# A change to a kernel

A Trainium2 kernel in raw Bass. Each change is traced through the code before it is run; then its result is given, and at the end why.

## The inputs

From the reference program:

~~~python
kernel_name = 'mk_flamingo_gated_d1_seqx_r4_2eb7bf'
~~~

The reference program's inputs, by name, type and shape:

~~~text
x: float32 [16, 256, 512]
ctx_2048: float32 [16, 256, 512]
g_xattn: float32 [1]
g_ffn: float32 [1]
L0_xattn_Wq: float32 [512, 2048]
L0_xattn_Wk: float32 [512, 2048]
L0_xattn_Wv: float32 [512, 2048]
L0_xattn_Wo: float32 [2048, 512]
L0_ffn_w_gate: float32 [2048, 512]
L0_ffn_w_up: float32 [2048, 512]
L0_ffn_w_down: float32 [512, 2048]
L0_ffn_ln_weight: float32 [2048]
~~~

## The kernel

This version passes the check below. Parts that the changes do not touch are left out, as marked.

~~~python
from contextlib import ExitStack
import numpy as np
import concourse.bass as bass
from concourse import mybir
F32 = mybir.dt.float32
F16 = mybir.dt.float16
BF16 = mybir.dt.bfloat16
I32 = mybir.dt.int32
U32 = mybir.dt.uint32
ALU = mybir.AluOpType
ACT = mybir.ActivationFunctionType
AX = mybir.AxisListType
ALL_MAX = bass.bass_isa.ReduceOp.max
ALL_ADD = bass.bass_isa.ReduceOp.add
P = 128
HI, LO = 0, 1
PAIRS = ((HI, HI), (HI, LO), (LO, HI))
LN_EPS, QUANT_EPS, RMS_EPS = 1e-5, 1e-5, 1e-6
QP = 127.0
MAGIC = 1.5 * 2.0 ** 23
EXP_BITS = 0x7F800000
# ... lines 22 to 29 stand in the diff
    HD = P
    NH = HD_ALL // HD
    NT = S // P
    KT = D // P
    Q = 4
    NQ = NH // Q
# ... lines 36 to 38 left out
    with ExitStack() as ctx:
        def sb(name, shape, dt):
            return ctx.enter_context(nc.sbuf_tensor(name, shape, dt))
        def sem(name):
            return ctx.enter_context(nc.semaphore(name))
        w_sb = {n: sb(f"w_{n}", [P, 2, KT * HD_ALL], F16) for n in "kqvo"}
        w_view = {n: w_sb[n][:, :, :].rearrange("p a (t n) -> p a t n", t=KT) for n in "kqv"}
        wo_view = w_sb["o"][:, :, :].rearrange("p a (h n) -> p a h n", h=NH)
        w_f32 = {n: w_sb[n][:, :, :].rearrange("p a n -> p (a n)").bitcast(F32) for n in "kqvo"}
# ... lines 48 to 54 stand in the diff
        resid = sb("resid", [P, NT, D], F32)
        split = sb("split", [P, NT, 2, D], F16)
        QK = sb("QK", [P, 2, 2, 2 * S], F16)
        Pf = sb("Pf", [P, 2, NT, S], F32)
# ... lines 59 to 64 stand in the diff
        wscl = sb("wscl", [P, 4], F32)
        gsb = sb("gsb", [P, 2], F32)
        kqk = sb("kqk", [P, 2], F32)
        cmax = sb("cmax", [P, 4], F32)
        bscl = sb("bscl", [P, 8], F32)
# ... lines 70 to 76 stand in the diff
        ssc = sb("ssc", [P, 2, NT], F32)
        rinv = sb("rinv", [P, 2, NT], F32)
# ... lines 79 to 86 stand in the diff
        gate_in, gate_tanh, konst_a, konst_done = sem("gate_in"), sem("gate_tanh"), sem("konst_a"), sem("konst_done")
        ident_zero, ident_done, power_done = sem("ident_zero"), sem("ident_done"), sem("power_done")
        x_in, c_in, resid_in, x1_out = sem("x_in"), sem("c_in"), sem("resid_in"), sem("x1_out")
        bn_done, mv_done, veps_done, rstd_done, rs_done = (sem(n) for n in ("bn_done", "mv_done", "veps_done", "rstd_done", "rs_done"))
        xn_done, split_hi, split_lo = sem("xn_done"), sem("split_hi"), sem("split_lo")
        cmax_done, call_done, cclip_done, cexp_done, cscl_done = (sem(n) for n in ("cmax_done", "call_done", "cclip_done", "cexp_done", "cscl_done"))
        nscl_done, bscl_done, oscl_done = sem("nscl_done"), sem("bscl_done"), sem("oscl_done")
        turned, turned_out = sem("turned"), sem("turned_out")
        qk_done, qk_hi, qk_lo = sem("qk_done"), sem("qk_hi"), sem("qk_lo")
        v_done, v_hi, v_lo = sem("v_done"), sem("v_hi"), sem("v_lo")
        s_done, mx_done, nb_done, exp_done = sem("s_done"), sem("mx_done"), sem("nb_done"), sem("exp_done")
        ssc_done, rinv_done, p_hi, p_lo = sem("ssc_done"), sem("rinv_done"), sem("p_hi"), sem("p_lo")
        pt_done, pt_out, pv_done, o_hi, o_lo = (sem(n) for n in ("pt_done", "pt_out", "pv_done", "o_hi", "o_lo"))
        y_done, y_out = sem("y_done"), sem("y_out")
        dve_passed, pool_passed = sem("dve_passed"), sem("pool_passed")
        block = ctx.enter_context(nc.Block())
        x_tiles = x.rearrange("b (t p) d -> b p t d", p=P)
        c_tiles = ctxt.rearrange("b (t p) d -> b p t d", p=P)
# ... lines 105 to 113 stand in the diff
        def wait(e, s, v):
            if not isinstance(v, int) or v > 0:
                e.wait_ge(s, v)
        def run(e, head_step, finish):
            def quad(b, k, first_quad=False, last=False):
                for i in range(Q):
                    n = b * NH + k * Q + i
                    head_step(n, b, k, i, first_quad, (not last or first_is_zero(k)))
            def first_is_zero(k):
                return isinstance(k, int) and k == 0
# ... lines 124 to 133 stand in the diff
            finish()
        NALL = NB * NH
        def back(k, i, by):
            if isinstance(k, int) and k == 0:
                return (i - by) % NH
# ... lines 139 to 148 stand in the diff
                sp.dma_start(resid[:, :, :], x_tiles[b]).then_inc(resid_in, 16)
# ... lines 150 to 190 stand in the diff
            def ctxt_max(b):
# ... lines 192 to 209 stand in the diff
                for t in range(NT):
                    wait(act, xn_done, NT * b + t + 1)
                    wait(act, turned, 2 * NT * b - NT + t + 1)
                    nc.scalar.activation(split[:, t, HI, :], xraw[:, t, :], ACT.Copy).then_inc(split_hi, 1)
            def split_c(b):
                for t in range(NT):
                    wait(act, cscl_done, b + 1)
                    wait(act, turned, 2 * NT * b + t + 1)
                    nc.scalar.activation(split[:, t, HI, :], craw[:, t, :], ACT.Copy, scale=cmax[:, 3:4]).then_inc(split_hi, 1)
            def v_unit(u, group):
# ... lines 220 to 246 stand in the diff
                for t in range(NT):
                    last = nc.scalar.activation(Pf[:, i % 2, t, :], Sp[i % 2][:, t * S:(t + 1) * S], ACT.Exp,
                                                bias=nb_[:, i % 2, t:t + 1], scale=bscl[:, 0:1],
                                                accum_out=ssum[:, i % 2, t:t + 1])
                last.then_inc(exp_done, 1)
            def pt_copy(n):
                wait(act, pt_done, n + 1)
                wait(act, pv_done, n)
                nc.scalar.activation(PT[:, :, :, :].rearrange("p a t q -> p (a t q)"), PTp16[:, :], ACT.Copy).then_inc(pt_out, 1)
            def qk_high(n, i):
                wait(act, qk_done, n + 1)
                wait(act, s_done, n - 1)
                nc.scalar.activation(QK[:, i % 2, HI, :], QKp[i % 2][:, :], ACT.Copy, scale=PROJ_SCALE).then_inc(qk_hi, 1)
            def o_high(n, h):
                wait(act, pv_done, n + 1)
                nc.scalar.activation(OT[:, bass.ds(h, 1), HI, :].rearrange("p a q -> p (a q)"), Op[:, 0:S], ACT.Copy,
                                     scale=1.0 / PROB_SCALE).then_inc(o_hi, 1)
            def head_step(n, b, k, i, first_quad, with_v):
                live = lambda lag: not first_quad or i >= lag
                quad0 = isinstance(k, int)
                last_batch = isinstance(b, int) and b == NB - 1
                if i > 0:
                    qk_high(n - 1, i - 1)
# ... lines 270 to 289 stand in the diff
                    o_high(n - 4, NH - 4 + lag)
                    if lag < 2:
                        softmax(n - 2, n % 2)
                    if lag < 3:
# ... lines 294 to 296 left out
        def _(dve):
            def x_stats(b):
                wait(dve, x_in, 16 * (b + 1))
                for t in range(NT):
                    nc.vector.bn_stats(bn[:, t, :], xraw[:, t, :]).then_inc(bn_done, 1)
                for t in range(NT):
                    wait_apart(dve, bn_done, NT * b + t + 1, dve_passed)
                    nc.vector.bn_aggr(mv[:, t, :], bn[:, t, :]).then_inc(mv_done, 1)
                for t in range(NT):
                    wait(dve, mv_done, NT * b + t + 1)
                    nc.vector.tensor_scalar_add(mv[:, t, 1:2], mv[:, t, 1:2], LN_EPS).then_inc(veps_done, 1)
            def norm_x(b):
                for t in range(NT):
                    wait(dve, rstd_done, NT * b + t + 1)
                    nc.vector.tensor_scalar_mul(rstd[:, t, 1:2], rstd[:, t, 0:1], LN_SCALE).then_inc(rs_done, 1)
                for t in range(NT):
# ... lines 313 to 322 stand in the diff
                nc.vector.tensor_scalar(scl.bitcast(I32), exp2.bitcast(I32), -1.0, float((254 + TOP) << 23),
                                        ALU.mult, ALU.add).then_inc(s_done_, 1)
            def ctxt_max(b):
                wait(dve, c_in, 16 * (b + 1))
                nc.vector.tensor_reduce(cmax[:, 0:1], craw[:, :, :], AX.XY, ALU.max, apply_absolute_value=True).then_inc(cmax_done, 1)
            def ctxt_scale(b):
                power_of_two(cmax[:, 1:2], bscl[:, 6:7], cmax[:, 2:3], cmax[:, 3:4],
                             (call_done, cclip_done, cexp_done, cscl_done), b + 1)
            def next_scales(b):
                wait(dve, konst_done, 2)
                wait(dve, cexp_done, b + 1)
                wait(dve, bscl_done, 2 * b)
                nc.vector.tensor_scalar(bscl[:, 3:4], cmax[:, 2:3], kqk[:, 0:1], None, ALU.mult).then_inc(nscl_done, 1)
                nc.vector.tensor_scalar(bscl[:, 5:6], cmax[:, 2:3], kqk[:, 1:2], None, ALU.mult).then_inc(nscl_done, 1)
# ... lines 337 to 340 left out
            def split_c_low(b):
                for t in range(NT):
                    wait(dve, split_hi, 2 * NT * b + NT + t + 1)
                    nc.vector.scalar_tensor_tensor(split[:, t, LO, :], craw[:, t, :], cmax[:, 3:4], split[:, t, HI, :],
                                                   ALU.mult, ALU.subtract).then_inc(split_lo, 1)
            def turn_out(b, which):
                for t in range(NT):
                    wait(dve, turned, 2 * NT * b + which * NT + t + 1)
                    par = b % 2
                    dst = xcT[:, bass.ds(par, 1), which, :, :, t * P:(t + 1) * P].rearrange("p o a k q -> p (o a k) q")
                    nc.vector.tensor_copy(dst, MISC[t][:, :].bitcast(F16).rearrange("p (a q) -> p a q", q=P)).then_inc(turned_out, 1)
            def v_low(u, group):
# ... lines 353 to 389 stand in the diff
            norm_x(0)
            ctxt_scale(0)
# ... lines 392 to 408 stand in the diff
                wait(dve, mx_done, n + 1)
                nc.vector.tensor_scalar(nb_[:, i % 2, :], mx[:, i % 2, :], bscl[:, 1:2], None, ALU.mult).then_inc(nb_done, 1)
            def probabilities(n, i):
                wait(dve, exp_done, n + 1)
# ... lines 413 to 421 left out
                for t in range(NT):
                    last = nc.vector.scalar_tensor_tensor(Ps[:, i % 2, LO, t, :], Pf[:, i % 2, t, :], rinv[:, i % 2, t:t + 1],
                                                          Ps[:, i % 2, HI, t, :], ALU.mult, ALU.subtract)
                last.then_inc(p_lo, 1)
            def qk_low(n, i):
                wait(dve, qk_hi, n + 1)
                nc.vector.scalar_tensor_tensor(QK[:, i % 2, LO, :], QKp[i % 2][:, :], PROJ_SCALE, QK[:, i % 2, HI, :],
                                               ALU.mult, ALU.subtract).then_inc(qk_lo, 1)
            def o_low(n, h):
                wait(dve, o_hi, n + 1)
                at = lambda part: OT[:, bass.ds(h, 1), part, :].rearrange("p a q -> p (a q)")
                nc.vector.scalar_tensor_tensor(at(LO), Op[:, 0:S], 1.0 / PROB_SCALE, at(HI), ALU.mult, ALU.subtract).then_inc(o_lo, 1)
            def output(b):
                wait(dve, resid_in, 16 * (b + 1))
                for t in range(NT):
                    wait(dve, y_done, NT * b + t + 1)
                    nc.vector.scalar_tensor_tensor(resid[:, t, :], MISC[t][:, :], bscl[:, 2:3], resid[:, t, :],
                                                   ALU.mult, ALU.add).then_inc(y_out, 1)
# ... lines 440 to 445 stand in the diff
                if live(4):
                    o_low(n - 4, back(k, i, 4))
                if live(2):
                    probabilities(n - 2, i)
                if live(1):
                    if quad0 and i == 1:
# ... lines 452 to 482 stand in the diff
                    o_low(n - 4, NH - 4 + lag)
                    if lag < 2:
                        probabilities(n - 2, n % 2)
                    if lag < 1:
                        row_max(n - 1, (n - 1) % 2)
                output(NB - 1)
# ... lines 489 to 508 stand in the diff
                for kt in range(KT):
                    for pw, pm in PAIRS:
                        last = nc.tensor.matmul(
                            QKp[i % 2][:, side * S:(side + 1) * S],
                            w[:, pw, kt, bass.ds(h * P, P)],
                            xcT[:, bass.ds(par, 1), side, pm, kt, :].rearrange("p a q -> p (a q)"),
                            start=(kt == 0 and (pw, pm) == PAIRS[0]), stop=(kt == KT - 1 and (pw, pm) == PAIRS[-1]))
                return last
            def v_tiles(u, b, group, tenant):
# ... lines 518 to 536 left out
            def turn_probs(n, i):
                wait(pe, p_lo, n + 1)
                wait(pe, pt_out, n)
                for part in (HI, LO):
                    for kt in range(NT):
                        for t in range(NT):
                            at = (part * NT + kt) * S + t * P
                            last = nc.tensor.transpose(PTp16[:, at:at + P], Ps[:, i % 2, part, t, kt * P:(kt + 1) * P], ident[:, :])
                last.then_inc(pt_done, 1)
            def values(n, h):
                wait(pe, pt_out, n + 1)
                wait(pe, o_lo, n)
                for kt in range(NT):
                    for pv, pp in PAIRS:
                        last = nc.tensor.matmul(Op[:, 0:S], V[:, pv, kt, bass.ds(h * P, P)], PT[:, pp, kt, :],
# ... lines 552 to 558 stand in the diff
                    for h in range(NH):
                        for po, pw in PAIRS:
                            last = nc.tensor.matmul(MISC[t][:, :], OT[:, h, po, t * P:(t + 1) * P], wo_view[:, pw, h, :],
# ... lines 562 to 571 stand in the diff
                quad0 = isinstance(k, int)
                last_batch = isinstance(b, int) and b == NB - 1
# ... lines 574 to 601 stand in the diff
                    turn_probs(n - 3, (n - 3) % 2)
                    if lag < 1:
                        scores(n - 1, (n - 1) % 2)
                    values(n - 3, NH - 3 + lag)
                output(NB - 1, (v_lo, NT * (NB * NQ - 1)))
            run(pe, head_step, finish)
def feed_forward(nc, x1, gate, w_gate, w_up, w_down, ln_weight, out):
    T, D = x1.shape
# ... lines 610 to 612 left out
    CH = 512
    NC = I // CH
    GROUP = 8
    XS = 6
    assert (KD, NC, KI) == (4, 4, 16) and TILES % 2 == 0
    with ExitStack() as ctx:
        def sb(name, shape, dt):
            return ctx.enter_context(nc.sbuf_tensor(name, shape, dt))
        def sem(name):
            return ctx.enter_context(nc.semaphore(name))
# ... lines 623 to 636 left out
        junk = sb("junk", [P, 2, CH], BF16)
        hq = sb("hq", [P, 2, I], BF16)
        hT = sb("hT", [P, KI, P], BF16)
        ident = sb("identb", [P, P], BF16)
        cst = sb("cst", [P, 3], F32)
        xdq = sb("xdq", [P, 2, 2], F32)
        gsb = sb("gsb2", [P, 2], F32)
# ... lines 644 to 652 left out
        wsum_done, wpart_done, wtot_done, wmean_done, winv_done, wdq_done = (sem(n) for n in (
# ... lines 654 to 661 left out
        h_turned, hT_done, y_done, y_out, stored = (sem(n) for n in ("h_turned", "hT_done", "fy_done", "fy_out", "stored"))
        block = ctx.enter_context(nc.Block())
        w_dram = [w_gate.rearrange("(t p) n -> p t n", p=P), w_up.rearrange("(t p) n -> p t n", p=P),
# ... lines 665 to 671 left out
        def wait(e, s, v):
            if not isinstance(v, int) or v > 0:
                e.wait_ge(s, v)
# ... lines 675 to 732 left out
                nc.gpsimd.tensor_tensor(xst[:, i, 8:9], xst[:, i, 15:16], cst[:, 1:2], ALU.pow).then_inc(xs_done["rstd"], 1)
# ... lines 734 to 741 left out
                nc.gpsimd.tensor_tensor(hst[:, i, 10:11], hst[:, i, 9:10], cst[:, 1:2], ALU.pow).then_inc(hs_done["rstd"], 1)
# ... lines 743 to 837 left out
        def _(dve):
            def weight_stats(j):
                dve.wait_ge(nat_in[j], 16)
                nc.vector.tensor_reduce(wsum[:, j, :], nat[:, j % 2, :].rearrange("p (a n) -> p a n", a=KI), AX.X, ALU.add,
                                        apply_absolute_value=True).then_inc(wsum_done, 1)
                dve.wait_ge(wsum_done, j + 1)
                nc.vector.tensor_reduce(wst[:, j, 0:1], wsum[:, j, :], AX.X, ALU.add).then_inc(wpart_done, 1)
            def weight_scale(j):
                dve.wait_ge(wtot_done, j + 1)
                nc.vector.tensor_scalar(wst[:, j, 2:3], wst[:, j, 1:2], 1.0 / (I * D), QUANT_EPS, ALU.mult, ALU.max).then_inc(wmean_done, 1)
                dve.wait_ge(wmean_done, j + 1)
                nc.vector.reciprocal(wst[:, j, 3:4], wst[:, j, 2:3]).then_inc(winv_done, 1)
                if j == 2:
                    dve.wait_ge(gate_tanh, 1)
                    nc.vector.tensor_scalar(wst[:, j, 4:5], wst[:, j, 2:3], gsb[:, 1:2], 1.0 / QP, ALU.mult, ALU.mult).then_inc(wdq_done, 1)
                else:
                    nc.vector.tensor_scalar_mul(wst[:, j, 4:5], wst[:, j, 2:3], 1.0 / QP).then_inc(wdq_done, 1)
# ... lines 855 to 865 left out
            def x_stats(t, i):
                S_ = xs_done
                col = lambda a: xst[:, i, a:a + 1]
                slot = x1t[:, bass.ds(t % XS, 1), :].rearrange("p a d -> p (a d)")
                wait(dve, x1_in, 16 * (t + 1))
                nc.vector.bn_stats(xst[:, i, 0:6], slot).then_inc(S_["bn"], 1)
# ... lines 872 to 893 left out
                nc.vector.tensor_scalar(col(12), col(11), col(8), QP, ALU.mult, ALU.mult).then_inc(S_["scale"], 1)
# ... lines 895 to 931 left out
                nc.vector.tensor_scalar(col(14), col(13), col(10), QP, ALU.mult, ALU.mult).then_inc(S_["scale"], 1)
# ... lines 933 to 1062 left out
def program(nc, x, ctxt, g_xattn, g_ffn, wq, wk, wv, wo, w_gate, w_up, w_down, ln_weight, out):
    NB, S, D = x.shape
# ... lines 1065 to 1082 left out
~~~

## The check

Each version is built for the chip and then run in the instruction-level simulator with its race detector on. The run must end, and the outputs must be finite and agree with the reference within bounds. A version can fail by a data race, a semaphore race, a deadlock, NaN or inf, wrong values, a read of memory that it has not written, or a refusal by the build. The simulator fills memory that was never written with NaN and refuses most reads of bytes that still belong to an earlier tile. The race detector takes semaphore waits and drains, with what follows from them, as order. Queue order serves between TensorE's matmuls and transposes, except in the row-tile case below; on another engine it does not order a compute instruction's write after an earlier compute instruction's read, whatever the distance. It also counts as data races, when nothing orders them, two engines on one PSUM bank and 32-partition quadrant, reads included; two matmuls from different row tiles of one tiling mode into one bank and quadrant; and two Pool instructions in which different Q7 cores both read or both write the same 16 partitions, the cores being counted from each operand's start partition. A wait on an engine's compute instruction covers its earlier compute instructions. Most reads of SBUF or PSUM bytes last written under another tensor's name are refused, padding included.

## Change 1, to the kernel above

~~~diff
--- before.py
+++ after.py
@@ -22,8 +22,10 @@
 TOP = 14
 LN_SCALE = 2.0 ** 11
 PROJ_SCALE = 2.0 ** -24
+V_SCALE = 2.0 ** -19
 PROB_SCALE = 2.0 ** 14
 TINY = 1e-30
+NORM_FLOOR = 2.0 ** -50
 def attention(nc, x, ctxt, gate, wq, wk, wv, wo, x1):
     NB, S, D = x.shape
     HD_ALL = wq.shape[1]
@@ -48,7 +50,7 @@
         VO = sb("VO", [P, 2, 2 * NT * HD_ALL], F16)
         V = VO[:, 0, :].rearrange("p (a t n) -> p a t n", a=2, t=NT)
         OT = VO[:, 1, :].rearrange("p (h a q) -> p h a q", h=NH, a=2)
-        vo_f32 = VO[:, :, :].rearrange("p a n -> p (a n)").bitcast(F32)
+        OT_f32 = VO[:, 1, :].bitcast(F32)
         xcT = sb("xcT", [P, 2, 2, 2, KT, S], F16)
         xraw = sb("xraw", [P, NT, D], F32)
         craw = sb("craw", [P, NT, D], F32)
@@ -59,6 +61,7 @@
         Ps = sb("Ps", [P, 2, 2, NT, S], F16)
         PT = sb("PT", [P, 2, NT, S], F16)
         ident = sb("ident", [P, P], F16)
+        wpart = sb("wpart", [P, 4, 4], F32)
         wmax = sb("wmax", [P, 4], F32)
         wall = sb("wall", [P, 4], F32)
         wexp = sb("wexp", [P, 4], F32)
@@ -70,7 +73,7 @@
         bn = sb("bn", [P, NT, 6], F32)
         mv = sb("mv", [P, NT, 2], F32)
         rstd = sb("rstd", [P, NT, 2], F32)
-        power = sb("power", [P, 1], F32)
+        power = sb("power", [P, 2], F32)
         mx = sb("mx", [P, 2, NT], F32)
         nb_ = sb("nb_", [P, 2, NT], F32)
         ssum = sb("ssum", [P, 2, NT], F32)
@@ -79,8 +82,10 @@
         ps = [ctx.enter_context(nc.psum_tensor(f"ps{i}", [P, 512], F32)) for i in range(8)]
         QKp, Sp, PTp, Op, MISC = ps[0:2], ps[2:4], ps[4], ps[5], ps[6:8]
         PTp16 = PTp[:, :].bitcast(F16)
-        w_in = {n: sem(f"w_in_{n}") for n in "kqvo"}
-        wo_half_in = sem("wo_half_in")
+        w_in = {n: [sem(f"w_in_{n}{c}") for c in range(4)] for n in "vkq"}
+        wo_in = [sem(f"wo_in{slot}") for slot in range(2)]
+        wpart_done, wsq_done, wtot_done = sem("wpart_done"), sem("wsq_done"), sem("wtot_done")
+        wo_scaled, wo_hi, wo_lo = sem("wo_scaled"), sem("wo_hi"), sem("wo_lo")
         wmax_done, wall_done, wscl_done = sem("wmax_done"), sem("wall_done"), sem("wscl_done")
         wclip_done, wexp_done = sem("wclip_done"), sem("wexp_done")
         whi_done, wlo_done = sem("whi_done"), sem("wlo_done")
@@ -105,9 +110,17 @@
         x1_tiles = x1.rearrange("b (t p) d -> b p t d", p=P)
         w_dram = {n: w.rearrange("(t p) n -> p t n", p=P) for n, w in (("k", wk), ("q", wq), ("v", wv))}
         wo_dram = wo.rearrange("(h p) n -> p h n", p=P)
-        w_stage = {"k": w_f32["o"], "v": w_f32["q"], "q": vo_f32, "o": w_f32["o"]}
-        ORDER = "kvqo"
-        HALF = NH // 2
+        ORDER = "vkqo"
+        CHUNKS, CW = 4, KT * 512
+        STAGE = {"v": "o", "k": "q", "q": "o"}
+        def staged(n, c):
+            return w_f32[STAGE[n]][:, c * CW:(c + 1) * CW].rearrange("p (t n) -> p t n", t=KT)
+        def split_of(n, part, c):
+            return w_view[n][:, part, :, c * 512:(c + 1) * 512]
+        def wo_slot(s):
+            return OT_f32[:, (s % 2) * CW:(s % 2 + 1) * CW]
+        def wo_split(part, c):
+            return w_sb["o"][:, part, c * CW:(c + 1) * CW]
         def wait_apart(e, s, v, passed):
             wait(e, s, v)
             e.sem_inc(passed, 1)
@@ -124,10 +137,13 @@
             quad(0, 0, first_quad=True)
             with e.Fori(1, NQ) as k:
                 quad(0, k)
-            with e.Fori(1, NB - 1) as b:
+            with e.Fori(1, NB - 2) as b:
                 quad(b, 0)
                 with e.Fori(1, NQ) as k:
                     quad(b, k)
+            quad(NB - 2, 0)
+            with e.Fori(1, NQ) as k:
+                quad(NB - 2, k)
             quad(NB - 1, 0, last=True)
             with e.Fori(1, NQ) as k:
                 quad(NB - 1, k, last=True)
@@ -139,10 +155,13 @@
             return k * Q + (i - by)
         @block.sync
         def _(sp):
-            def load_raw(b):
+            def load_x(b):
+                wait(sp, split_lo, 2 * NT * b - NT)
+                wait(sp, split_hi, 2 * NT * b - NT)
+                sp.dma_start(xraw[:, :, :], x_tiles[b]).then_inc(x_in, 16)
+            def load_c(b):
                 wait(sp, split_lo, 2 * NT * b)
                 wait(sp, split_hi, 2 * NT * b)
-                sp.dma_start(xraw[:, :, :], x_tiles[b]).then_inc(x_in, 16)
                 sp.dma_start(craw[:, :, :], c_tiles[b]).then_inc(c_in, 16)
             def load_resid(b):
                 wait(sp, x1_out, 16 * b)
@@ -150,41 +169,54 @@
             def store_x1(b):
                 wait(sp, y_out, NT * (b + 1))
                 sp.dma_start(x1_tiles[b], resid[:, :, :]).then_inc(x1_out, 16)
+            def load_weight(n):
+                for c in range(CHUNKS):
+                    if n == "q":
+                        sp.wait_ge(whi_done, c + 1)
+                        sp.wait_ge(wlo_done, c + 1)
+                    sp.dma_start(staged(n, c), w_dram[n][:, :, c * 512:(c + 1) * 512]).then_inc(w_in[n][c], 16)
+            load_x(0)
+            load_c(0)
             sp.dma_start(gsb[:, 0:1], gate.rearrange("(a n) -> a n", a=1).to_broadcast([P, 1])).then_inc(gate_in, 16)
-            load_raw(0)
-            for n in ORDER[:3]:
-                sp.dma_start(w_stage[n].rearrange("p (t n) -> p t n", t=KT), w_dram[n]).then_inc(w_in[n], 16)
-            load_resid(0)
-            sp.wait_ge(whi_done, 1)
-            sp.wait_ge(wlo_done, 1)
-            sp.dma_start(w_stage["o"].rearrange("p (h n) -> p h n", h=NH), wo_dram).then_inc(w_in["o"], 16)
-            for half in range(2):
-                sp.wait_ge(whi_done, 3 + half)
-                sp.wait_ge(wlo_done, 3 + half)
-                sp.wait_ge(wmax_done, 4)
-                sp.dma_start(vo_f32[:, 4096:8192].rearrange("p (h n) -> p h n", h=HALF),
-                             wo_dram[:, half * HALF:(half + 1) * HALF, :]).then_inc(wo_half_in, 16)
-            load_raw(1)
-            with sp.Fori(1, NB - 1) as b:
-                load_raw(b + 1)
+            for n in "vkq":
+                load_weight(n)
+            load_x(1)
+            for s in range(2 * CHUNKS):
+                if 2 <= s < 6:
+                    sp.wait_ge(wsq_done, CHUNKS + s - 1)
+                elif s >= 6:
+                    sp.wait_ge(wo_lo, s - 5)
+                c = s % CHUNKS
+                sp.dma_start(wo_slot(s).rearrange("p (h n) -> p h n", h=Q), wo_dram[:, c * Q:(c + 1) * Q, :]).then_inc(wo_in[s % 2], 16)
+                if s == 3:
+                    load_c(1)
+                    load_resid(0)
+            load_x(2)
+            load_c(2)
+            with sp.Fori(1, NB - 2) as b:
+                load_x(b + 2)
+                load_c(b + 2)
                 store_x1(b - 1)
                 load_resid(b)
-            store_x1(NB - 2)
-            load_resid(NB - 1)
+            for b in (NB - 2, NB - 1):
+                store_x1(b - 1)
+                load_resid(b)
             store_x1(NB - 1)
             sp.wait_ge(x1_out, 16 * NB)
         @block.gpsimd
         def _(pool):
             nc.gpsimd.memset(ident[:, :], 0.0).then_inc(ident_zero, 1)
-            nc.gpsimd.memset(power[:, :], -0.5).then_inc(power_done, 1)
+            nc.gpsimd.memset(power[:, 0:1], -0.5).then_inc(power_done, 1)
+            nc.gpsimd.memset(power[:, 1:2], 0.5).then_inc(power_done, 1)
             pool.wait_ge(ident_zero, 1)
             nc.gpsimd.affine_select(out=ident[:, :], in_=ident[:, :], compare_op=ALU.not_equal, fill=1.0, base=0,
                                     pattern=[[-1, P]], channel_multiplier=1).then_inc(ident_done, 1)
-            pool.wait_ge(power_done, 1)
-            def normalise(b):
+            pool.wait_ge(power_done, 2)
+            def x_rstd(b):
                 for t in range(NT):
                     wait(pool, veps_done, NT * b + t + 1)
-                    nc.gpsimd.tensor_tensor(rstd[:, t, 0:1], mv[:, t, 1:2], power[:, :], ALU.pow).then_inc(rstd_done, 1)
+                    nc.gpsimd.tensor_tensor(rstd[:, t, 0:1], mv[:, t, 1:2], power[:, 0:1], ALU.pow).then_inc(rstd_done, 1)
+            def split_x_low(b):
                 for t in range(NT):
                     wait(pool, split_hi, 2 * NT * b + t + 1)
                     nc.gpsimd.tensor_tensor(split[:, t, LO, :], xraw[:, t, :], split[:, t, HI, :], ALU.subtract).then_inc(split_lo, 1)
@@ -192,18 +224,38 @@
                 wait(pool, cexp_done, b)
                 wait_apart(pool, cmax_done, b + 1, pool_passed)
                 nc.gpsimd.partition_all_reduce(cmax[:, 1:2], cmax[:, 0:1], P, ALL_MAX).then_inc(call_done, 1)
-            def weight_max(j):
+            def weight_bound(j):
                 pool.wait_ge(wmax_done, j + 1)
-                nc.gpsimd.partition_all_reduce(wall[:, j:j + 1], wmax[:, j:j + 1], P, ALL_MAX).then_inc(wall_done, 1)
+                if ORDER[j] in "kq":
+                    nc.gpsimd.partition_all_reduce(wall[:, j:j + 1], wmax[:, j:j + 1], P, ALL_MAX).then_inc(wall_done, 1)
+                else:
+                    nc.gpsimd.partition_all_reduce(wmax[:, j:j + 1], wmax[:, j:j + 1], P, ALL_ADD).then_inc(wtot_done, 1)
+                    pool.wait_ge(wtot_done, j // 3 + 1)
+                    nc.gpsimd.tensor_tensor(wall[:, j:j + 1], wmax[:, j:j + 1], power[:, 1:2], ALU.pow).then_inc(wall_done, 1)
+            def wo_low(c):
+                pool.wait_ge(wo_hi, c + 1)
+                nc.gpsimd.tensor_tensor(wo_split(LO, c), wo_slot(c), wo_split(HI, c), ALU.subtract).then_inc(wo_lo, 1)
+            def for_next(b, second):
+                split_x_low(b + 1)
+                ctxt_max(b + 1)
+                if second:
+                    x_rstd(b + 2)
             ctxt_max(0)
-            normalise(0)
+            x_rstd(0)
+            split_x_low(0)
             for j in range(4):
-                weight_max(j)
+                weight_bound(j)
+            x_rstd(1)
+            split_x_low(1)
+            wo_low(0)
+            wo_low(1)
             ctxt_max(1)
-            normalise(1)
-            with pool.Fori(1, NB - 1) as b:
-                ctxt_max(b + 1)
-                normalise(b + 1)
+            wo_low(2)
+            wo_low(3)
+            x_rstd(2)
+            with pool.Fori(1, NB - 2) as b:
+                for_next(b, True)
+            for_next(NB - 2, False)
         @block.scalar
         def _(act):
             def split_x(b):
@@ -220,27 +272,47 @@
                 for t in range(NT):
                     wait(act, v_done, NT * u + t + 1)
                     nc.scalar.activation(V[:, HI, t, bass.ds(group * 512, 512)], MISC[t][:, :], ACT.Copy,
-                                         scale=PROJ_SCALE).then_inc(v_hi, 1)
-            def split_weight(j):
+                                         scale=V_SCALE).then_inc(v_hi, 1)
+            def weight_squares(j, c, junk, junk_free):
                 n = ORDER[j]
+                if n == "o":
+                    act.wait_ge(wo_in[c % 2], 16 * (c // 2 + 1))
+                else:
+                    act.wait_ge(w_in[n][c], 16)
+                if junk_free:
+                    act.wait_ge(wsq_done, junk_free)
+                src = wo_slot(c) if n == "o" else w_f32[STAGE[n]][:, c * CW:(c + 1) * CW]
+                nc.scalar.activation(junk, src, ACT.Square, accum_out=wpart[:, j, c:c + 1]).then_inc(wsq_done, 1)
+            def split_weight(j, c):
                 act.wait_ge(wscl_done, j + 1)
-                if n == "o":
-                    for half in range(2):
-                        act.wait_ge(wo_half_in, 16 * (half + 1))
-                        nc.scalar.activation(w_sb["o"][:, HI, half * 4096:(half + 1) * 4096], vo_f32[:, 4096:8192], ACT.Copy,
-                                             scale=wscl[:, j:j + 1]).then_inc(whi_done, 1)
-                else:
-                    if n == "q":
-                        act.wait_ge(wlo_done, 2)
-                    nc.scalar.activation(w_sb[n][:, HI, :], w_stage[n], ACT.Copy, scale=wscl[:, j:j + 1]).then_inc(whi_done, 1)
+                if j == 2:
+                    act.wait_ge(wlo_done, 2 * CHUNKS)
+                nc.scalar.activation(split_of(ORDER[j], HI, c), staged(ORDER[j], c), ACT.Copy, scale=wscl[:, j:j + 1]).then_inc(whi_done, 1)
+            def split_wo(c):
+                s = CHUNKS + c
+                act.wait_ge(wo_in[s % 2], 16 * (s // 2 + 1))
+                act.wait_ge(wscl_done, 4)
+                nc.scalar.activation(wo_slot(s), wo_slot(s), ACT.Copy, scale=wscl[:, 3:4]).then_inc(wo_scaled, 1)
+                act.wait_ge(wo_scaled, c + 1)
+                act.wait_ge(wlo_done, 3 * CHUNKS)
+                nc.scalar.activation(wo_split(HI, c), wo_slot(s), ACT.Copy).then_inc(wo_hi, 1)
+            split_x(0)
+            weight_squares(0, 0, w_sb["v"][:, HI, 0:CW].bitcast(BF16), 0)
+            split_c(0)
+            for c in range(1, CHUNKS):
+                weight_squares(0, c, w_sb["v"][:, HI, c * CW:(c + 1) * CW].bitcast(BF16), 0)
             act.wait_ge(gate_in, 16)
             nc.scalar.activation(gsb[:, 1:2], gsb[:, 0:1], ACT.Tanh).then_inc(gate_tanh, 1)
-            split_x(0)
-            split_c(0)
-            for j in range(4):
-                split_weight(j)
+            for c in range(CHUNKS):
+                split_weight(0, c)
             for u in range(3):
                 v_unit(u, u)
+            for c in range(CHUNKS):
+                split_weight(1, c)
+            for c in range(CHUNKS):
+                weight_squares(3, c, Ps[:, :, :, :, :].rearrange("p b a t k -> p (b a t k)").bitcast(BF16), CHUNKS + c if c else 0)
+            for c in range(CHUNKS):
+                split_weight(2, c)
             def softmax(n, i):
                 wait(act, nb_done, n + 1)
                 wait(act, p_lo, n - 1)
@@ -270,20 +342,24 @@
                 if live(4):
                     if i == 0 and not quad0:
                         wait(act, y_done, NT * b)
+                        if isinstance(b, int) and b == 0:
+                            act.wait_ge(wo_lo, CHUNKS)
                     o_high(n - 4, back(k, i, 4))
                 if live(2):
                     softmax(n - 2, i % 2)
                 if live(3):
                     pt_copy(n - 3)
+                if quad0 and i == 3 and not last_batch:
+                    split_c(b + 1)
                 if i == 3:
                     qk_high(n, i)
                     if with_v:
                         v_unit(b * NQ + k + 3, 3 if quad0 else k - 1)
-                if quad0 and not last_batch:
-                    if i == 1:
-                        split_x(b + 1)
-                    if i == 2:
-                        split_c(b + 1)
+                if first_quad and i >= 2:
+                    split_wo(2 * i - 4)
+                    split_wo(2 * i - 3)
+                if quad0 and i == 0 and not last_batch:
+                    split_x(b + 1)
             def finish():
                 for lag in range(LAG + 1):
                     n = NALL + lag
@@ -313,10 +389,10 @@
                     wait(dve, rs_done, NT * b + t + 1)
                     nc.vector.tensor_scalar(xraw[:, t, :], xraw[:, t, :], mv[:, t, 0:1], rstd[:, t, 1:2],
                                             ALU.subtract, ALU.mult).then_inc(xn_done, 1)
-            def power_of_two(src, clipped, exp2, scl, sems, count):
+            def power_of_two(src, clipped, exp2, scl, sems, count, floor=TINY):
                 all_done, clip_done, e_done, s_done_ = sems
                 wait(dve, all_done, count)
-                nc.vector.tensor_scalar_max(clipped, src, TINY).then_inc(clip_done, 1)
+                nc.vector.tensor_scalar_max(clipped, src, floor).then_inc(clip_done, 1)
                 wait(dve, clip_done, count)
                 nc.vector.tensor_scalar(exp2.bitcast(I32), clipped.bitcast(I32), EXP_BITS, None, ALU.bitwise_and).then_inc(e_done, 1)
                 wait(dve, e_done, count)
@@ -353,37 +429,37 @@
                 for t in range(NT):
                     wait(dve, v_hi, NT * u + t + 1)
                     cols = bass.ds(group * 512, 512)
-                    nc.vector.scalar_tensor_tensor(V[:, LO, t, cols], MISC[t][:, :], PROJ_SCALE, V[:, HI, t, cols],
+                    nc.vector.scalar_tensor_tensor(V[:, LO, t, cols], MISC[t][:, :], V_SCALE, V[:, HI, t, cols],
                                                    ALU.mult, ALU.subtract).then_inc(v_lo, 1)
-            def weight_max(j):
+            def weight_max(j, c):
                 n = ORDER[j]
-                dve.wait_ge(w_in[n], 16)
-                nc.vector.tensor_reduce(wmax[:, j:j + 1], w_stage[n], AX.X, ALU.max, apply_absolute_value=True).then_inc(wmax_done, 1)
+                dve.wait_ge(w_in[n][c], 16)
+                nc.vector.tensor_reduce(wpart[:, j, c:c + 1], w_f32[STAGE[n]][:, c * CW:(c + 1) * CW], AX.X, ALU.max,
+                                        apply_absolute_value=True).then_inc(wpart_done, 1)
             def weight_scale(j):
+                by_max = ORDER[j] in "kq"
+                if by_max:
+                    dve.wait_ge(wpart_done, j * CHUNKS)
+                else:
+                    dve.wait_ge(wsq_done, (j // 3 + 1) * CHUNKS)
+                nc.vector.tensor_reduce(wmax[:, j:j + 1], wpart[:, j, :], AX.X, ALU.max if by_max else ALU.add).then_inc(wmax_done, 1)
                 power_of_two(wall[:, j:j + 1], bscl[:, 7:8], wexp[:, j:j + 1], wscl[:, j:j + 1],
-                             (wall_done, wclip_done, wexp_done, wscl_done), j + 1)
-            def split_weight_low(j):
+                             (wall_done, wclip_done, wexp_done, wscl_done), j + 1, TINY if by_max else NORM_FLOOR)
+            def split_weight_low(j, c):
                 n = ORDER[j]
-                if n == "o":
-                    for half in range(2):
-                        dve.wait_ge(whi_done, j + half + 1)
-                        cols = slice(half * 4096, (half + 1) * 4096)
-                        nc.vector.scalar_tensor_tensor(w_sb["o"][:, LO, cols], vo_f32[:, 4096:8192], wscl[:, j:j + 1],
-                                                       w_sb["o"][:, HI, cols], ALU.mult, ALU.subtract).then_inc(wlo_done, 1)
-                else:
-                    dve.wait_ge(whi_done, j + 1)
-                    nc.vector.scalar_tensor_tensor(w_sb[n][:, LO, :], w_stage[n], wscl[:, j:j + 1], w_sb[n][:, HI, :],
-                                                   ALU.mult, ALU.subtract).then_inc(wlo_done, 1)
+                dve.wait_ge(whi_done, CHUNKS * j + c + 1)
+                nc.vector.scalar_tensor_tensor(split_of(n, LO, c), staged(n, c), wscl[:, j:j + 1], split_of(n, HI, c),
+                                               ALU.mult, ALU.subtract).then_inc(wlo_done, 1)
             def constants():
                 dve.wait_ge(wexp_done, 4)
-                ik, iv, iq, io = range(4)
+                ik, iv, iq, io = (ORDER.index(n) for n in "kvqo")
                 nc.vector.tensor_scalar(kqk[:, 0:1], wexp[:, iq:iq + 1], wexp[:, ik:ik + 1], None, ALU.mult).then_inc(konst_a, 1)
                 nc.vector.tensor_scalar(kqk[:, 1:2], wexp[:, iv:iv + 1], wexp[:, io:io + 1], None, ALU.mult).then_inc(konst_a, 1)
                 dve.wait_ge(konst_a, 2)
                 dve.wait_ge(gate_tanh, 1)
                 nc.vector.tensor_scalar_mul(kqk[:, 0:1], kqk[:, 0:1],
                                             SCALE * 2.0 ** (-3 * TOP) / LN_SCALE / PROJ_SCALE ** 2).then_inc(konst_done, 1)
-                nc.vector.tensor_scalar(kqk[:, 1:2], kqk[:, 1:2], gsb[:, 1:2], 2.0 ** (-3 * TOP) / PROJ_SCALE,
+                nc.vector.tensor_scalar(kqk[:, 1:2], kqk[:, 1:2], gsb[:, 1:2], 2.0 ** (-3 * TOP) / V_SCALE,
                                         ALU.mult, ALU.mult).then_inc(konst_done, 1)
             ctxt_max(0)
             x_stats(0)
@@ -392,17 +468,21 @@
             turn_out(0, 0)
             split_c_low(0)
             turn_out(0, 1)
-            for j in range(3):
-                weight_max(j)
-                weight_scale(j)
-                split_weight_low(j)
-            weight_max(3)
-            weight_scale(3)
-            constants()
-            next_scales(0)
-            split_weight_low(3)
-            for u in range(3):
-                v_low(u, u)
+            weight_scale(0)
+            for c in range(CHUNKS):
+                split_weight_low(0, c)
+            v_low(0, 0)
+            for c in range(CHUNKS):
+                weight_max(1, c)
+            weight_scale(1)
+            v_low(1, 1)
+            for c in range(CHUNKS):
+                weight_max(2, c)
+            weight_scale(2)
+            v_low(2, 2)
+            for c in range(CHUNKS):
+                split_weight_low(1, c)
+            split_weight_low(2, 0)
             def row_max(n, i):
                 wait(dve, s_done, n + 1)
                 nc.vector.tensor_reduce(mx[:, i % 2, :], Sp[i % 2][:, :].rearrange("p (t k) -> p t k", t=NT), AX.X, ALU.max).then_inc(mx_done, 1)
@@ -440,6 +520,7 @@
             def head_step(n, b, k, i, first_quad, with_v):
                 live = lambda lag: not first_quad or i >= lag
                 quad0 = isinstance(k, int)
+                second = not (isinstance(b, int) and b >= NB - 2)
                 last_batch = isinstance(b, int) and b == NB - 1
                 if i > 0:
                     qk_low(n - 1, i - 1)
@@ -452,31 +533,40 @@
                         take_score_scale(b)
                         dve.wait_ge(bscl_done, 2 * b + 2)
                     row_max(n - 1, (i - 1) % 2)
+                if first_quad:
+                    if i == 0:
+                        weight_scale(3)
+                        constants()
+                        next_scales(0)
+                        x_stats(1)
+                        norm_x(1)
+                        split_weight_low(2, 1)
+                    if i == 1:
+                        split_weight_low(2, 2)
+                        split_weight_low(2, 3)
+                if quad0 and i == 2 and not last_batch:
+                    turn_out(b + 1, 0)
+                if quad0 and i == 3:
+                    if not last_batch:
+                        ctxt_max(b + 1)
+                        if second:
+                            x_stats(b + 2)
+                        ctxt_scale(b + 1)
+                        split_c_low(b + 1)
+                        if second:
+                            norm_x(b + 2)
+                    if not first_quad:
+                        output(b - 1)
+                    wait(dve, y_out, NT * b)
+                    nc.vector.tensor_copy(bscl[:, 2:3], bscl[:, 5:6]).then_inc(oscl_done, 1)
+                    if not last_batch:
+                        wait(dve, oscl_done, b + 1)
+                        next_scales(b + 1)
+                        turn_out(b + 1, 1)
                 if i == 3:
                     qk_low(n, i)
-                if i == 3:
-                    if quad0:
-                        if not first_quad:
-                            output(b - 1)
-                        wait(dve, y_out, NT * b)
-                        nc.vector.tensor_copy(bscl[:, 2:3], bscl[:, 5:6]).then_inc(oscl_done, 1)
-                        if not last_batch:
-                            wait(dve, oscl_done, b + 1)
-                            next_scales(b + 1)
                     if with_v:
                         v_low(b * NQ + k + 3, 3 if quad0 else k - 1)
-                if quad0 and not last_batch:
-                    if i == 0:
-                        ctxt_max(b + 1)
-                        x_stats(b + 1)
-                    if i == 1:
-                        norm_x(b + 1)
-                        ctxt_scale(b + 1)
-                    if i == 2:
-                        turn_out(b + 1, 0)
-                        split_c_low(b + 1)
-                    if i == 3:
-                        turn_out(b + 1, 1)
             def finish():
                 for lag in range(LAG + 1):
                     n = NALL + lag
@@ -489,20 +579,16 @@
             run(dve, head_step, finish)
         @block.tensor
         def _(pe):
-            def turn(b, which, ahead=False):
-                for t in range(NT):
-                    wait(pe, split_lo, 2 * NT * b + which * NT + t + 1)
-                    wait(pe, split_hi, 2 * NT * b + which * NT + t + 1)
-                    if not ahead:
-                        wait(pe, v_lo, NT * ((b - 1) * NQ + 2 + which) + t + 1)
-                    elif which == 1:
-                        wait(pe, turned_out, 2 * NT * b + t + 1)
-                    out = MISC[t][:, :].bitcast(F16)
-                    for part in (HI, LO):
-                        for kt in range(KT):
-                            last = nc.tensor.transpose(out[:, (part * KT + kt) * P:(part * KT + kt + 1) * P],
-                                                       split[:, t, part, kt * P:(kt + 1) * P], ident[:, :])
-                    last.then_inc(turned, 1)
+            def turn(b, which, t, tenant):
+                wait(pe, split_lo, 2 * NT * b + which * NT + t + 1)
+                wait(pe, split_hi, 2 * NT * b + which * NT + t + 1)
+                wait(pe, tenant[0], tenant[1] + t + 1)
+                out = MISC[t][:, :].bitcast(F16)
+                for part in (HI, LO):
+                    for kt in range(KT):
+                        last = nc.tensor.transpose(out[:, (part * KT + kt) * P:(part * KT + kt + 1) * P],
+                                                   split[:, t, part, kt * P:(kt + 1) * P], ident[:, :])
+                last.then_inc(turned, 1)
             def project(n, b, h, i, side):
                 w = w_view["qk"[side]]
                 par = b % 2
@@ -552,7 +638,7 @@
                                                 start=(kt == 0 and (pv, pp) == PAIRS[0]), stop=(kt == NT - 1 and (pv, pp) == PAIRS[-1]))
                 last.then_inc(pv_done, 1)
             def output(b, tenant):
-                pe.wait_ge(wlo_done, 5)
+                pe.wait_ge(wo_lo, CHUNKS)
                 wait(pe, o_lo, NH * (b + 1))
                 for t in range(NT):
                     wait(pe, tenant[0], tenant[1] + t + 1)
@@ -562,10 +648,12 @@
                                                     start=(h == 0 and (po, pw) == PAIRS[0]), stop=(h == NH - 1 and (po, pw) == PAIRS[-1]))
                     last.then_inc(y_done, 1)
             pe.wait_ge(ident_done, 1)
-            turn(0, 0, ahead=True)
-            turn(0, 1, ahead=True)
-            pe.wait_ge(wlo_done, 3)
+            for t in range(NT):
+                turn(0, 0, t, (split_lo, 0))
+            for t in range(NT):
+                turn(0, 1, t, (turned_out, 0))
             for u in range(3):
+                pe.wait_ge(wlo_done, u + 1)
                 v_tiles(u, 0, u, (turned_out, NT) if u == 0 else (v_lo, NT * (u - 1)))
             def head_step(n, b, k, i, first_quad, with_v):
                 live = lambda lag: not first_quad or i >= lag
@@ -574,28 +662,37 @@
                 h = k * Q + i
                 if quad0 and i == 0:
                     wait(pe, turned_out, 2 * NT * (b + 1))
+                if isinstance(b, int) and b == 0 and i == 0:
+                    pe.wait_ge(wlo_done, 2 * CHUNKS + (1 if first_quad else CHUNKS))
                 wait(pe, qk_lo, n - 1)
                 project(n, b, h, i, 0)
                 if live(3):
                     turn_probs(n - 3, (i + 1) % 2)
                 if live(1):
                     scores(n - 1, (i + 1) % 2)
-                project(n, b, h, i, 1).then_inc(qk_done, 1)
-                if quad0 and i == 2 and not last_batch:
-                    turn(b + 1, 0)
-                if i == 3:
+                if quad0 and i == 3:
+                    if not first_quad:
+                        output(b - 1, (v_lo, NT * (b * NQ + 2)) if last_batch else (turned_out, 2 * NT * (b + 1)))
+                    tenant = (turned_out, 2 * NT) if first_quad else (y_out, NT * (b - 1))
+                    if not last_batch:
+                        turn(b + 1, 1, 0, tenant)
+                    project(n, b, h, i, 1).then_inc(qk_done, 1)
+                    if not last_batch:
+                        turn(b + 1, 1, 1, tenant)
+                else:
+                    project(n, b, h, i, 1).then_inc(qk_done, 1)
+                if live(3):
+                    values(n - 3, back(k, i, 3))
+                if quad0 and i == 1 and not last_batch:
+                    for t in range(NT):
+                        turn(b + 1, 0, t, (v_lo, NT * (b * NQ + 2)))
+                if i == 3 and with_v:
+                    u = b * NQ + k + 3
                     if quad0:
-                        if not first_quad:
-                            output(b - 1, (v_lo, NT * (b * NQ + 2)) if last_batch else (turned_out, 2 * NT * (b + 1)))
-                        v_tiles(b * NQ + k + 3, b, 3, (turned_out, 2 * NT) if first_quad else (y_out, NT * (b - 1)))
-                        if not last_batch:
-                            turn(b + 1, 1)
-                    elif with_v:
-                        u = b * NQ + k + 3
+                        v_tiles(u, b, 3, tenant if last_batch else (turned_out, 2 * NT * (b + 1) + NT))
+                    else:
                         wait(pe, turned_out, 2 * NT * (b + 2))
                         v_tiles(u, b + 1, k - 1, (v_lo, NT * (u - 1)))
-                if live(3):
-                    values(n - 3, back(k, i, 3))
             def finish():
                 for lag in range(LAG):
                     n = NALL + lag
~~~

### Trace

1. The hunks in order.
 - Constants: V_SCALE 2^-19 and NORM_FLOOR are new.
 - Buffers: OT_f32 views VO[:,1,:]; wpart is new; power has two columns.
 - Semaphores: per-chunk w_in, wo_in[2], wpart_done, wsq_done, wtot_done, wo_scaled/hi/lo.
 - Staging: order "vkqo", chunks of CW = 2048 fp32.
 - Quad loop: batch NB-2 is peeled.
 - SP: load_x and load_c split; wo loaded twice, through two slots.
 - Pool: sum-of-squares bound for v and o, wo_low, x_rstd moved ahead.
 - ACT: squares, chunked splits, split_wo, split_x at i=0, split_c at i=3.
 - DVE: chunked maxima, weight_scale, and a new order of batch b+1 and b+2 work in quad 0.
 - PE: turn by tile with a tenant; turn, output and v_tiles reordered.

2. Sizes. QKp holds 2*S in 512 columns, so S=256 and NT=2. KT=4 and HD_ALL=2048 give 8192 fp32 per stage, four chunks of 2048. OT_f32 is 8192 fp16 = 4096 fp32, exactly two wo slots. Ps has 2*2*2*256 = 2048 elements, equal to the squares' bf16 output. Growth is some dozens of bytes. All fit.

3. Can staging overwrite live bytes? v sits in w_sb["o"]; q chunk c replaces it after `sp.wait_ge(whi_done, c + 1)` and the matching wlo_done, the two readers in the split. k sits in w_sb["q"]; q's split writes there after `act.wait_ge(wlo_done, 2 * CHUNKS)`, that is 8, all of k. wo's final split overwrites q's stage after wlo_done 12. Closed.

4. The wo slots. s=2..5 wait wsq_done 5,6,7,8, the squares of wo chunks 0..3. s=6 and 7 wait wo_lo 1 and 2. wo_in[0] counts 16, 32, 48, 64 for s=0,2,4,6, and each load follows a reader that waited for the full earlier count, so two DMAs never share the count in flight. This closes.

5. Squares and bounds. v squares write their junk into w_sb["v"] HI, and split_weight(0, c) rewrites it after wscl_done 1, which follows wsq_done 4. DVE thresholds are wsq_done 4 (j=0) and 8 (j=3), wpart_done 4 and 8 (j=1,2). wtot_done is 1 then 2 by `j // 3 + 1`. The in-place partition_all_reduce on wmax has one source column and a wait before its next reader; the Trainium skill does not say anything against it.

6. Range of V. The Frobenius norm scaled below 2^15 bounds each column. A context row is at most 2^15*sqrt(512), so the product is at most about 2^34.5, and times 2^-19 this is about 46,300, below the fp16 limit. constants() divides by V_SCALE, with indices from ORDER.index. Values close.

7. The preamble. PE v_tiles(u) waits wlo_done u+1, which is v chunk u. DVE runs scale 0, v low splits, v_low(0), k max, scale 1, v_low(1), q max, scale 2, v_low(2), k low splits, q low 0. ACT runs v splits, v_unit 0..2, k splits, wo squares, q splits. Each wait is on something the other engine reaches first: whi_done 9 needs wsq_done 8, which SP feeds with s=0..3. No cycle.

8. First quad, i=0. DVE waits wsq_done 8 in weight_scale(3); Pool answers in weight_bound(3), then x_rstd(1) gives rstd_done 3,4, and norm_x(1) runs. ACT split_x(1) gets xn_done 3,4. PE needs wlo_done 9 only: heads 0..3 lie in chunk 0. i=1: DVE does row_max(0), then q low chunks 2,3, reaching wlo_done 12. PE turn(1,0,t) waits v_lo 5,6. Both are met.

9. i=2 on ACT: softmax(0), then split_wo(0) and split_wo(1), giving wo_hi 1,2. Pool's wo_low(0), wo_low(1) give wo_lo 2, SP issues s=6,7 and then load_x(2). DVE turn_out(1,0) brings turned_out to 6.

10. i=3 on DVE, in order: `ctxt_max(b + 1)`, `x_stats(b + 2)`, `ctxt_scale(b + 1)`, `split_c_low(b + 1)`, `norm_x(b + 2)`, the bscl copy, next_scales(1), `turn_out(b + 1, 1)`, then qk_low(3) and v_low(3). `second` is true for b=0, since load_x(2) already implies NB of at least 3. x_in 48 arrives by step 9, and call_done 2 comes from Pool's ctxt_max(1). ACT split_c(1) follows, so split_c_low(1) also gets through.

11. Does norm_x(2) get its operand? It executes `wait(dve, rstd_done, NT * b + t + 1)` with b=2, so rstd_done >= 5. Batches 0 and 1 gave 4. Increment 5 is in Pool's x_rstd(2), and Pool's order is `ctxt_max(1)`, `wo_low(2)`, `wo_low(3)`, `x_rstd(2)`. wo_low(2) executes `pool.wait_ge(wo_hi, c + 1)` with c=2, so wo_hi >= 3.

12. Who raises wo_hi to 3? ACT's split_wo(2): `split_wo(2 * i - 4)` at i=3. It stands after the block `if i == 3: qk_high(n, i); if with_v: v_unit(...)`. with_v is true, as quad(0, 0, first_quad=True) leaves last False. v_unit(3, 3) waits `v_done, NT * u + t + 1`, that is 7; units 0..2 gave 6.

13. Who raises v_done to 7? PE's v_tiles(3, 0, 3, tenant) with tenant `(turned_out, 2 * NT * (b + 1) + NT)` = (turned_out, 6), so tile 0 needs turned_out 7. The wait inside v_tiles is in left-out lines, but the pair has the form turn and output wait on as tenant[1] + t + 1, and MISC[0] still holds turn(1,1,0), unread. turned_out after batch 0 is 4 and after turn_out(1,0) is 6. Increment 7 is turn_out(1,1) on DVE, behind norm_x(2).

14. The circle closes: DVE norm_x(2) waits rstd_done 5; Pool x_rstd(2) stands behind wo_low(2), waiting wo_hi 3; ACT split_wo(2) stands behind v_unit(3), waiting v_done 7; PE v_tiles(3) waits turned_out 7; that increment stands behind norm_x(2). Could another increment meet one? rstd_done has only Pool as source, wo_hi only split_wo, and turned_out only turn_out. None does. Each queue is in program order, so timing does not matter.

15. Remaining places. split_lo has two incrementing engines: Pool's fifth increment needs xn_done from norm_x(1), which DVE issues after split_c_low(0), and DVE's seventh comes after turn_out(1,0), past Pool's 5,6. mv is rewritten in x_stats(2) after x_in, which SP gives after split_hi 6, so norm_x(1)'s reads are covered. No race is found before the stall.

16. Forecast. Staging, counts and scales close. The four-engine cycle at the first quad's fourth head is certain on every schedule, given the tenant wait, and nothing seen fails before it. The version should hang.

Verdict before the run: it deadlocks (chance of passing: 4 in 100).

### Result

The version deadlocked.

~~~text
DeadlockException: Deadlock detected!
simulate(): machine quiescent with 51 timeline(s) still parked — deadlock:
  core 0 I-114: parked on SemWait { wait: SyncWait { sync_type: semaphore, id: 145, ant_name: Some("split_lo"), wait_mode: sem_ge_reg, wait_value: None, wait_reg: Some("SP_tmp_111") }, receive_overhead_ns: 0 }
  core 0 I-1402: parked on SemWait { wait: SyncWait { sync_type: semaphore, id: 141, ant_name: Some("rstd_done"), wait_mode: sem_ge_imm, wait_value: Some(5), wait_reg: None }, receive_overhead_ns: 7 }
  core 0 I-204: parked on SemWait { wait: SyncWait { sync_type: semaphore, id: 118, ant_name: Some("wo_hi"), wait_mode: sem_ge_imm, wait_value: Some(3), wait_reg: None }, receive_overhead_ns: 35 }
[cut]
~~~

## Trying a fix

Steps 11 to 14 found it: the printed `rstd_done` 5 is DVE's norm_x(2), and `wo_hi` 3 is Pool's wo_low(2), standing ahead of x_rstd(2). The list is cut. Pool must issue x_rstd(2) first; its inputs need only `wo_lo` 2, so ACT's order can stay.

~~~diff
--- before.py
+++ after.py
@@ -251,7 +251,7 @@
             wo_low(1)
             ctxt_max(1)
+            x_rstd(2)
             wo_low(2)
             wo_low(3)
-            x_rstd(2)
             with pool.Fori(1, NB - 2) as b:
                 for_next(b, True)
~~~

x_rstd(2) now waits only for veps_done 5 and 6 from x_stats(2), whose load_x(2) needs wo_lo 2 and splits already made. norm_x(2), turn_out(1,1), v_tiles(3), v_unit(3), split_wo(2) and the last wo_low calls then follow. No count or buffer changes, and for_next already uses the order ctxt_max, x_rstd. The risk is a fault in later batches that the stall hid; walking their waits shows no cycle, so a pass is likely. Chance of passing: 83 in 100.

The patched version passed the check.

The pass confirms that issuing `x_rstd(2)` earlier lets the first quad and the later batches finish; the patched version was not run on a chip. It cures the fault by reordering, with no added wait. `wo_low(2)` and `wo_low(3)` now stand behind `x_stats(2)`, which adds no constraint: given the tenant wait of step 13, `wo_hi` 3 comes only after `norm_x(2)` anyway. "need only `wo_lo` 2" is too narrow: `load_x(2)` also waits `split_lo` and `split_hi` 6, both reached. The walk of later batches partly rested on left-out lines.

## Why change 1 failed

The deciding rule comes from the code: each engine meets its own waits in program order, so an increment behind an unmet wait does not come until that wait is met. Before the change, Pool's calls for each batch waited on no weight split that ACT makes inside the head loop. The Trainium skill's page on debugging hangs names an unsatisfiable set of semaphore waits as a cause, so a chip would hang too (not run).

The trace in hindsight. The forecast was right, and steps 11 to 14 decided it. Step 13 rested on a left-out wait inside `v_tiles`; the result supports it, but the visible part of the message does not print the PE or ACT wait. The `split_lo` entry fits SP parked in its loop's first trip, at `load_x(3)` waiting 10, which likely means that `load_c(2)` got past `split_lo` 8. That bears out steps 9 and 10: `wo_lo` reached 2 and `split_c_low(1)` finished.

To carry over. When work for a later batch is moved ahead on several engines, take each new early wait and list what stands before its increment on the producer's queue. Follow those waits through the other engines until they end or return to the first one.
